# A change to a kernel

A Trainium2 kernel in Tile for eight cores. Each change is traced through the code before it is run; then its result is given, and at the end why.

## The inputs

From the reference program:

~~~python
kernel_name = 'mk_sandwich_d1_jaxref_r8_aa481d'
_drawn_inputs = setup_float32
def setup_float32(seed: int=0):
    np.random.seed(seed)
    _w = jnp.asarray
    def _L0_attn_setup():
        import jax, jax.numpy as jnp
        import numpy as np
        B, N, C = (2, 256, 128)
        H = 16
        D = C // H
        key = jax.random.key(0)
        ks = jax.random.split(key, 5)
        s = 0.02
        return {'x': jax.random.normal(ks[0], (B, N, C), dtype=jnp.float32), 'qkv_w': jax.random.normal(ks[1], (C, 3 * C), dtype=jnp.float32) * s, 'qkv_b': jax.random.normal(ks[2], (3 * C,), dtype=jnp.float32) * s, 'proj_w': jax.random.normal(ks[3], (C, C), dtype=jnp.float32) * s, 'proj_b': jax.random.normal(ks[4], (C,), dtype=jnp.float32) * s}
    _L0_attn_in = _L0_attn_setup()
    def _L0_ffn_setup():
        import jax, jax.numpy as jnp
        import numpy as np
        D_IN, D_HID = (128, 512)
        def _ternary(key, shape):
            return jax.random.randint(key, shape, -1, 2).astype(jnp.float32)
        def _tlin(x, w, s):
            return jnp.einsum('bsi,oi->bso', x, w) * s
        key = jax.random.key(0)
        ks = jax.random.split(key, 12)
        inv = lambda fan: 1.0 / np.sqrt(fan).astype(np.float32)
        return {'x': jax.random.normal(ks[0], (4, 256, D_IN), dtype=jnp.float32), 'w1_w': _ternary(ks[1], (D_HID, D_IN)), 'w1_s': jax.random.uniform(ks[2], (D_HID,), dtype=jnp.float32) * inv(D_IN), 'w2_w': _ternary(ks[3], (D_HID, D_IN)), 'w2_s': jax.random.uniform(ks[4], (D_HID,), dtype=jnp.float32) * inv(D_IN), 'h1_w': _ternary(ks[5], (D_HID, D_HID)), 'h1_s': jax.random.uniform(ks[6], (D_HID,), dtype=jnp.float32) * inv(D_HID), 'h2_w': _ternary(ks[7], (D_HID, D_HID)), 'h2_s': jax.random.uniform(ks[8], (D_HID,), dtype=jnp.float32) * inv(D_HID), 'w3_w': _ternary(ks[9], (D_IN, D_HID)), 'w3_s': jax.random.uniform(ks[10], (D_IN,), dtype=jnp.float32) * inv(D_HID)}
    _L0_ffn_in = _L0_ffn_setup()
    _d = {'L0_attn_x': _L0_attn_in['x'], 'L0_attn_qkv_w': _L0_attn_in['qkv_w'], 'L0_attn_qkv_b': _L0_attn_in['qkv_b'], 'L0_attn_proj_w': _L0_attn_in['proj_w'], 'L0_attn_proj_b': _L0_attn_in['proj_b'], 'L0_ffn_w1_w': _L0_ffn_in['w1_w'], 'L0_ffn_w1_s': _L0_ffn_in['w1_s'], 'L0_ffn_w2_w': _L0_ffn_in['w2_w'], 'L0_ffn_w2_s': _L0_ffn_in['w2_s'], 'L0_ffn_h1_w': _L0_ffn_in['h1_w'], 'L0_ffn_h1_s': _L0_ffn_in['h1_s'], 'L0_ffn_h2_w': _L0_ffn_in['h2_w'], 'L0_ffn_h2_s': _L0_ffn_in['h2_s'], 'L0_ffn_w3_w': _L0_ffn_in['w3_w'], 'L0_ffn_w3_s': _L0_ffn_in['w3_s']}
    _x0 = _d['L0_attn_x']
    _d['L0_attn_x'] = jax.random.normal(jax.random.fold_in(jax.random.key(0), 1), (16, 512, 128), dtype=_x0.dtype)
    del _x0
    return _d
def setup_float32(seed=0):
    import zlib
    import numpy as np
    out = dict(_drawn_inputs(seed))
    spreads = {}
    factors = {}
    for name, (base, spread) in spreads.items():
        noise = np.random.default_rng([zlib.crc32(name.encode()), seed]).standard_normal(out[name].shape)
        drawn = base * np.exp(spread * noise) if base else spread * noise
        out[name] = jnp.asarray(drawn.astype(out[name].dtype))
    for name, factor in factors.items():
        out[name] = (out[name] * factor).astype(out[name].dtype)
    return out
def setup_inputs():
    return {k: jnp.asarray(v).astype(jnp.bfloat16) for k, v in setup_float32(0).items()}
~~~

## The kernel

This version passes the check below.

~~~python
import numpy as np
import concourse.bass as bass
import concourse.tile as tile
from concourse import mybir
from concourse.libnrt import PhysicalAddress
from concourse.replica_groups import get_cc_xor_peer_info
from concourse.libnrt import get_dma_mask_from_physical, logical_to_physical_core_id
from concourse.masks import make_identity
F32 = mybir.dt.float32
BF = mybir.dt.bfloat16
I32 = mybir.dt.int32
AF = mybir.ActivationFunctionType
OP = mybir.AluOpType
ET = mybir.EngineType
AX = mybir.AxisListType
P = 128
C = 128
H = 16
D = 8
EPS = 1e-5
SCALE = float(D) ** -0.5
SAFE = 70.0
UNITS = ((0, 0, (0, 1)), (0, 1, (0, 1)), (1, 0, (0, 1)), (1, 1, (0, 1)))
SB = 3
MB = 1
def input_shard_spec():
    return {"L0_attn_x": (("core_a", "core_b", "hbm"), None, None)}
def kernel(tc, ins, outs):
    nc = tc.nc
    x_in = ins["L0_attn_x"]
    out = outs[0]
    import contextlib
    es = contextlib.ExitStack()
    with es:
        cst = es.enter_context(tc.sbuf_pool(name="cst", bufs=1))
        wk = es.enter_context(tc.sbuf_pool(name="wk", bufs=3))
        ptp = es.enter_context(tc.sbuf_pool(name="ptp", bufs=6))
        ps_s = es.enter_context(tc.psum_pool(name="ps_s", bufs=SB))
        ps_o = es.enter_context(tc.psum_pool(name="ps_o", bufs=1))
        ps_m = es.enter_context(tc.psum_pool(name="ps_m", bufs=MB))
        es.enter_context(tc.manual_schedule(engines={ET.Activation}))
        x_sb = [cst.tile([P, 2, 2, C], BF, name=f"x{b}") for b in range(2)]
        wqkv = cst.tile([P, 384], BF, name="wqkv")
        brow0 = cst.tile([1, 384], BF, name="brow0")
        bvB = cst.tile([P, 128], BF, name="bvB")
        pbB = cst.tile([P, 128], BF, name="pbB")
        projw = cst.tile([P, 128], BF, name="projw")
        qkvb = ins["L0_attn_qkv_b"]
        nc.sync.dma_start(out=x_sb[0][:], in_=x_in[0, :, :].rearrange("(u p t) c -> p u t c", u=2, t=2))
        nc.scalar.dma_start(out=wqkv[:], in_=ins["L0_attn_qkv_w"][:, :])
        nc.scalar.dma_start(out=brow0[:], in_=qkvb[:].unsqueeze(0))
        nc.sync.dma_start(out=x_sb[1][:], in_=x_in[1, :, :].rearrange("(u p t) c -> p u t c", u=2, t=2))
        nc.gpsimd.dma_start(out=bvB[:], in_=qkvb[256:384].unsqueeze(0).broadcast_to([P, 128]))
        nc.gpsimd.dma_start(out=pbB[:], in_=ins["L0_attn_proj_b"][:].unsqueeze(0).broadcast_to([P, 128]))
        wnat = {}
        snat = {}
        for nm, o, i in (("w1", 512, 128), ("w2", 512, 128), ("h1", 512, 512), ("h2", 512, 512), ("w3", 128, 512)):
            oc = o // P
            wnat[nm] = cst.tile([P, oc, i], BF, name=f"wn_{nm}")
            snat[nm] = cst.tile([P, oc], BF, name=f"sn_{nm}")
            nc.sync.dma_start(out=wnat[nm][:], in_=ins[f"L0_ffn_{nm}_w"][:, :].rearrange("(p oc) i -> p oc i", oc=oc))
            nc.sync.dma_start(out=snat[nm][:], in_=ins[f"L0_ffn_{nm}_s"][:].rearrange("(p oc) -> p oc", oc=oc))
            if nm == "w2":
                nc.sync.dma_start(out=projw[:], in_=ins["L0_attn_proj_w"][:, :])
        ident = cst.tile([P, P], BF, name="ident")
        make_identity(nc, ident[:])
        nhalf = cst.tile([P, 4], F32, name="nhalf")
        nc.gpsimd.memset(nhalf[:], -0.5)
        one1 = cst.tile([1, 1], BF, name="one1")
        nc.vector.memset(one1[:], 1.0)
        onec = cst.tile([P, 1], BF, name="onec")
        nc.vector.memset(onec[:], 1.0)
        wqk = cst.tile([P, 2, 4, P], BF, name="wqk")
        nc.vector.memset(wqk[:], 0.0)
        brow = cst.tile([1, 2, 4, P], BF, name="brow")
        nc.vector.memset(brow[:], 0.0)
        nc.vector.memset(brow[:, 1, :, :].rearrange("p j (i e) -> p (j i) e", i=4)[:, :, D:D + 1], 1.0)
        negmax = [cst.tile([P, 4, 512], BF, name=f"negmax{b}") for b in range(2)]
        vaug = [cst.tile([P, 4, H, D + 1], BF, name=f"vaug{b}") for b in range(2)]
        for b in range(2):
            nc.vector.memset(negmax[b][:], 0.0)
            nc.vector.memset(vaug[b][:, :, :, D:D + 1], 1.0)
        def rstd_of(mv, n):
            r = wk.tile([P, n, 1], F32, name="rs")
            ve = wk.tile([P, n, 1], F32, name="ve")
            nc.gpsimd.tensor_scalar(ve[:], mv[:, :, 1:2], EPS, None, op0=OP.add)
            nc.gpsimd.tensor_tensor(r[:], ve[:], nhalf[:, 0:n].unsqueeze(2), op=OP.pow)
            return r
        def stats(srcs):
            n = len(srcs)
            st = wk.tile([P, n, 6], F32, name="st")
            mv = wk.tile([P, n, 2], F32, name="mv")
            for k, s in enumerate(srcs):
                nc.vector.bn_stats(st[:, k, :], s)
            for k in range(n):
                nc.vector.bn_aggr(mv[:, k, :], st[:, k, :])
            return mv, rstd_of(mv, n)
        def layer_norm(b):
            mv, r = stats([x_sb[b][:, u, t, :] for u in range(2) for t in range(2)])
            xn = cst.tile([P, 4, C], BF, name=f"xn{b}")
            for k in range(4):
                eng = nc.gpsimd if k % 2 else nc.vector
                eng.tensor_scalar(xn[:, k, :], x_sb[b][:, k // 2, k % 2, :], mv[:, k, 0:1], r[:, k, :], op0=OP.subtract, op1=OP.mult)
            return xn
        xn = [None, None]
        xn[0] = layer_norm(0)
        for s in range(2):
            nc.scalar.copy(
                wqk[:, s, :, :].rearrange("p j (i e) -> p j i e", i=4)[:, :, :, 0:D],
                wqkv[:, s * 128:(s + 1) * 128].rearrange("p (j i e) -> p j i e", j=4, i=4),
            )
        wsq = cst.tile([P, 256], BF, name="wsq")
        nc.scalar.activation(wsq[:], wqkv[:, 0:256], AF.Square)
        bsq = cst.tile([1, 256], BF, name="bsq")
        nc.scalar.activation(bsq[:], brow0[:, 0:256], AF.Square)
        for s in range(2):
            nc.scalar.copy(
                brow[:, s, :, :].rearrange("p j (i e) -> p j i e", i=4)[:, :, :, 0:D],
                brow0[:, s * 128:(s + 1) * 128].rearrange("p (j i e) -> p j i e", j=4, i=4),
            )
        cps = ps_m.tile([1, 256], F32, name="m")
        nc.tensor.matmul(cps[:], lhsT=onec[:], rhs=wsq[:], start=True, stop=False)
        nc.tensor.matmul(cps[:], lhsT=one1[:], rhs=bsq[:], start=False, stop=True)
        hn = cst.tile([1, 32], F32, name="hn")
        nc.vector.tensor_reduce(hn[:], cps[:].rearrange("p (g e) -> p g e", e=D), axis=AX.X, op=OP.add)
        hp = cst.tile([1, 16], F32, name="hp")
        nc.vector.tensor_tensor(hp[:], hn[:, 0:16], hn[:, 16:32], op=OP.mult)
        hm = cst.tile([1, 1], F32, name="hm")
        nc.vector.reduce_max(hm[:], hp[:], axis=AX.X)
        flag = cst.tile([1, 1], I32, name="flag")
        limit = (SAFE / (129.0 * SCALE)) ** 2
        nc.vector.tensor_scalar(flag[:], hm[:], limit, None, op0=OP.is_gt)
        unsafe = nc.values_load(flag[0:1, 0:1], engines=[ET.PE, ET.DVE], min_val=0, max_val=1)
        bcol = cst.tile([P, 8], F32, name="bcol")
        bps = ps_m.tile([P, 8], F32, name="m")
        for s in range(2):
            for j in range(4):
                nc.tensor.matmul(bps[:, s * 4 + j:s * 4 + j + 1], lhsT=brow[:, s, j, :], rhs=one1[:], start=True, stop=True)
        nc.vector.tensor_copy(bcol[:], bps[:])
        qT = [[cst.tile([P, 512], BF, name=f"qT{b}{j}") for j in range(4)] for b in range(2)]
        kT = [[cst.tile([P, 512], BF, name=f"kT{b}{j}") for j in range(4)] for b in range(2)]
        def transposed(b):
            tp = ps_m.tile([P, 512], BF, name="m")
            for k in range(4):
                nc.tensor.transpose(tp[:, k * P:(k + 1) * P], xn[b][:, k, :], ident[:])
            xnT = wk.tile([P, 512], BF, name="xnT")
            nc.vector.tensor_copy(xnT[:], tp[:])
            return xnT
        def qk(b, j, xnT, kact=False, slow=False):
            pq = ps_s.tile([P, 2, 512], F32, name="s")
            for s in range(2):
                nc.tensor.matmul(pq[:, s, :], lhsT=wqk[:, s, j, :], rhs=xnT[:], start=True, stop=True)
            if slow:
                nc.vector.tensor_scalar(qT[b][j][:], pq[:, 0, :], bcol[:, j:j + 1], None, op0=OP.add)
            else:
                nc.vector.scalar_tensor_tensor(qT[b][j][:], pq[:, 0, :], bcol[:, j:j + 1], negmax[b][:, j, :], op0=OP.add, op1=OP.add)
            if kact:
                nc.scalar.activation(kT[b][j][:], pq[:, 1, :], AF.Identity, bias=bcol[:, 4 + j:5 + j])
            else:
                nc.vector.tensor_scalar(kT[b][j][:], pq[:, 1, :], bcol[:, 4 + j:5 + j], None, op0=OP.add)
        def vproj(b, xnT):
            pv = ps_m.tile([P, 512], F32, name="m")
            for k in range(4):
                nc.tensor.matmul(pv[:, k * P:(k + 1) * P], lhsT=xnT[:, k * P:(k + 1) * P], rhs=wqkv[:, 256:384], start=True, stop=True)
            nc.vector.tensor_tensor(
                vaug[b][:, :, :, 0:D], pv[:].rearrange("p (k h e) -> p k h e", k=4, e=D),
                bvB[:].rearrange("p (h e) -> p h e", e=D).unsqueeze(1).broadcast_to([P, 4, H, D]), op=OP.add)
        def row_max(b):
            with tc.If(unsafe):
                xnT = transposed(b)
                for j in range(4):
                    qk(b, j, xnT, slow=True)
                mx = wk.tile([P, 4, 4, 4], F32, name="mx")
                for j in range(4):
                    for t in range(4):
                        for ip in range(2):
                            ps = ps_s.tile([P, 2, 512], F32, name="s")
                            for k in range(2):
                                i = ip * 2 + k
                                nc.tensor.matmul(ps[:, k, :], lhsT=qT[b][j][32 * i:32 * i + 32, t * P:(t + 1) * P],
                                                 rhs=kT[b][j][32 * i:32 * i + 32, :], start=True, stop=True, tile_position=(32 * i, 0))
                            nc.vector.reduce_max(mx[:, t, j, ip * 2:ip * 2 + 2], ps[:], axis=AX.X)
                for j in range(4):
                    mp = wk.tile([P, 4, P], BF, name="mp")
                    nc.vector.memset(mp[:], 0.0)
                    nc.vector.tensor_scalar(mp[:].rearrange("p t (i e) -> p t i e", i=4)[:, :, :, D], mx[:, :, j, :], -1.0, None, op0=OP.mult)
                    tp = ps_m.tile([P, 512], BF, name="m")
                    for t in range(4):
                        nc.tensor.transpose(tp[:, t * P:(t + 1) * P], mp[:, t, :], ident[:])
                    nc.vector.tensor_copy(negmax[b][:, j, :], tp[:])
        wT = {}
        wS = {}
        def scale_weight(nm, mul=1.0):
            w, s = wnat[nm], snat[nm]
            oc, i = w.shape[1], w.shape[2]
            ws = cst.tile([P, oc, i], BF, name=f"ws_{nm}")
            sf = cst.tile([P, oc], F32, name=f"sf_{nm}")
            nc.gpsimd.tensor_scalar(sf[:], s[:], mul, None, op0=OP.mult)
            for a in range(oc):
                nc.gpsimd.tensor_scalar(ws[:, a, :], w[:, a, :], sf[:, a:a + 1], None, op0=OP.mult)
            wS[nm] = ws
            wT[nm] = cst.tile([P, i // P, oc, P], BF, name=f"wT_{nm}")
        def turn_weight(nm, g):
            ws = wS[nm]
            oc, i = ws.shape[1], ws.shape[2]
            ic = i // P
            blocks = [(k, a) for k in range(ic) for a in range(oc)][g * 4:g * 4 + 4]
            flat = wT[nm][:].rearrange("p k a o -> p (k a o)")
            tp = ps_m.tile([P, 4 * P], BF, name="m")
            for n, (k, a) in enumerate(blocks):
                src = ws[:, a, :].rearrange("p (m c) -> p c m", c=ic)[:, k, :] if ic > 1 else ws[:, a, :]
                nc.tensor.transpose(tp[:, n * P:(n + 1) * P], src, ident[:])
            nc.vector.tensor_copy(flat[:, g * 4 * P:(g * 4 + len(blocks)) * P], tp[:, 0:len(blocks) * P])
        NU = len(UNITS)
        nq = [P * len(ts) for _, _, ts in UNITS]
        po = {}
        groups = []
        for u in range(NU):
            nk = 512 // nq[u]
            for j in range(4):
                for k in range(0, 4, nk):
                    groups.append((u, j, list(range(k, k + nk))))
        first = {u: min(g for g, x in enumerate(groups) if x[0] == u) for u in range(NU)}
        def scores(g):
            u, j, ks = groups[g]
            b, qh, ts = UNITS[u]
            q0 = qh * 256 + ts[0] * P
            n = nq[u]
            ps = [ps_s.tile([P, 2, len(ks), n], F32, name="s") for _ in range(2)]
            for x, kt in enumerate(ks):
                for i in range(4):
                    nc.tensor.matmul(ps[i // 2][:, i % 2, x, :], lhsT=kT[b][j][32 * i:32 * i + 32, kt * P:(kt + 1) * P],
                                     rhs=qT[b][j][32 * i:32 * i + 32, q0:q0 + n],
                                     start=True, stop=True, tile_position=(32 * i, 0))
            pts = []
            for c in range(2):
                pt = ptp.tile([P, 2, len(ks), n], BF, name="pt")
                nc.scalar.activation(pt[:], ps[c][:], AF.Exp, scale=SCALE)
                pts.append(pt)
            return pts
        def av(g, pts):
            u, j, ks = groups[g]
            b, qh, ts = UNITS[u]
            begin = g == first[u]
            if begin:
                po[u] = ps_o.tile([P, len(ts), H, D + 1], F32, name="o")
            for i in range(4):
                for x, kt in enumerate(ks):
                    for t in range(len(ts)):
                        nc.tensor.matmul(po[u][:, t, 4 * j + i, :], lhsT=pts[i // 2][:, i % 2, x, t * P:(t + 1) * P],
                                         rhs=vaug[b][:, kt, 4 * j + i, :],
                                         start=begin, stop=(kt == 3), skip_group_check=True)
                        begin = False
        x1 = [cst.tile([P, len(UNITS[u][2]), C], F32, name=f"x1_{u}") for u in range(NU)]
        xn2T = [cst.tile([P, nq[u]], BF, name=f"xn2T{u}") for u in range(NU)]
        def xpart(u):
            b, qh, ts = UNITS[u]
            return x_sb[b][:, qh, ts[0]:ts[-1] + 1, :]
        def post(u):
            n = len(UNITS[u][2])
            rec = wk.tile([P, n, H, 1], F32, name="rec")
            nc.vector.reciprocal(rec[:], po[u][:, :, :, D:D + 1])
            o_sb = wk.tile([P, n, H, D], BF, name="o_sb")
            nc.vector.tensor_tensor(o_sb[:], po[u][:, :, :, 0:D], rec[:].broadcast_to([P, n, H, D]), op=OP.mult)
            tp = ps_m.tile([P, n * P], BF, name="m")
            for t in range(n):
                nc.tensor.transpose(tp[:, t * P:(t + 1) * P], o_sb[:, t, :, :].rearrange("p h e -> p (h e)"), ident[:])
            oT = wk.tile([P, n * P], BF, name="oT")
            nc.vector.tensor_copy(oT[:], tp[:])
            pp = ps_m.tile([P, n, C], F32, name="m")
            for t in range(n):
                nc.tensor.matmul(pp[:, t, :], lhsT=oT[:, t * P:(t + 1) * P], rhs=projw[:], start=True, stop=True)
            a = wk.tile([P, n, C], F32, name="a")
            nc.vector.tensor_tensor(a[:], pp[:], pbB[:].unsqueeze(1).broadcast_to([P, n, C]), op=OP.add)
            mv, r = stats([a[:, t, :] for t in range(n)])
            for t in range(n):
                nc.vector.tensor_scalar(a[:, t, :], a[:, t, :], mv[:, t, 0:1], r[:, t, :], op0=OP.subtract, op1=OP.mult)
            nc.vector.tensor_tensor(x1[u][:], a[:], xpart(u), op=OP.add)
            mv, r = stats([x1[u][:, t, :] for t in range(n)])
            xn2 = wk.tile([P, n, C], BF, name="xn2")
            for t in range(n):
                nc.vector.tensor_scalar(xn2[:, t, :], x1[u][:, t, :], mv[:, t, 0:1], r[:, t, :], op0=OP.subtract, op1=OP.mult)
            tp = ps_m.tile([P, n * P], BF, name="m")
            for t in range(n):
                nc.tensor.transpose(tp[:, t * P:(t + 1) * P], xn2[:, t, :], ident[:])
            nc.vector.tensor_copy(xn2T[u][:], tp[:])
        def bufs(nm, dt=BF):
            return [cst.tile([P, 4, nq[u]], dt, name=f"{nm}{u}") for u in range(NU)]
        a_sb, th, us, gT, hp1, hp2, h1, h2 = (bufs("a"), bufs("th", F32), bufs("us"), bufs("gT"), bufs("hp1"), bufs("hp2"), bufs("h1"), bufs("h2"))
        yo = [cst.tile([P, len(UNITS[u][2]), C], BF, name=f"yo{u}") for u in range(NU)]
        def layer(w, u, src, lo=0, hi=4):
            ic = wT[w].shape[1]
            if (hi - lo) * nq[u] > 512:
                ps = ps_s.tile([P, hi - lo, nq[u]], F32, name="s")
            else:
                ps = ps_m.tile([P, hi - lo, nq[u]], F32, name="m")
            for o in range(lo, hi):
                for i in range(ic):
                    nc.tensor.matmul(ps[:, o - lo, :], lhsT=wT[w][:, i, o, :], rhs=src(i), start=(i == 0), stop=(i == ic - 1))
            return ps
        def ffn_w1(u, direct=False):
            ps = layer("w1", u, lambda i: xn2T[u][:])
            if direct:
                for h in range(2):
                    sl = slice(2 * h, 2 * h + 2)
                    nc.scalar.activation(th[u][:, sl, :], ps[:, sl, :], AF.Tanh, scale=0.5)
                    nc.vector.scalar_tensor_tensor(us[u][:, sl, :], th[u][:, sl, :], 1.0, ps[:, sl, :], op0=OP.add, op1=OP.mult)
            else:
                nc.vector.tensor_copy(a_sb[u][:], ps[:])
        def tanh(u):
            nc.scalar.activation(th[u][:], a_sb[u][:], AF.Tanh, scale=0.5)
        def ffn_w2(u, direct=False):
            if not direct:
                nc.vector.scalar_tensor_tensor(us[u][:], th[u][:], 1.0, a_sb[u][:], op0=OP.add, op1=OP.mult)
            ps = layer("w2", u, lambda i: xn2T[u][:])
            for h in range(2):
                sl = slice(2 * h, 2 * h + 2)
                nc.vector.tensor_tensor(gT[u][:, sl, :], ps[:, sl, :], us[u][:, sl, :], op=OP.mult)
        def ffn_h(u, n, h, direct=False):
            w, src, pre, dst = (("h1", gT, hp1, h1), ("h2", h1, hp2, h2))[n - 1]
            if direct:
                if h:
                    return
                ps = layer(w, u, lambda i: src[u][:, i, :])
                for h in range(2):
                    sl = slice(2 * h, 2 * h + 2)
                    nc.scalar.activation(dst[u][:, sl, :], ps[:, sl, :], AF.Gelu)
            else:
                sl = slice(2 * h, 2 * h + 2)
                ps = layer(w, u, lambda i: src[u][:, i, :], 2 * h, 2 * h + 2)
                nc.vector.tensor_copy(pre[u][:, sl, :], ps[:])
        def gelu(u, n):
            pre, dst = ((hp1, h1), (hp2, h2))[n - 1]
            nc.scalar.activation(dst[u][:], pre[u][:], AF.Gelu)
        def ffn_out(u):
            n = len(UNITS[u][2])
            py = ps_m.tile([P, n, C], F32, name="m")
            for t in range(n):
                for i in range(4):
                    nc.tensor.matmul(py[:, t, :], lhsT=h2[u][:, i, t * P:(t + 1) * P], rhs=wT["w3"][:, i, 0, :], start=(i == 0), stop=(i == 3))
            mv, r = stats([py[:, t, :] for t in range(n)])
            y = wk.tile([P, n, C], F32, name="y")
            for t in range(n):
                nc.vector.tensor_scalar(y[:, t, :], py[:, t, :], mv[:, t, 0:1], r[:, t, :], op0=OP.subtract, op1=OP.mult)
            nc.vector.tensor_tensor(yo[u][:], y[:], x1[u][:], op=OP.add)
        gath = [cst.tile([P, 8, len(UNITS[u][2]), C], BF, name=f"gath{u}") for u in range(NU)]
        out_v = out.rearrange("(r b) (q p t) c -> p r b q t c", b=2, q=2, t=2)
        cch = []
        def open_cc():
            for u in range(NU):
                nc.gpsimd.memset(gath[u][:], 0.0)
            cch.append(es.enter_context(tc.collective(replica_groups=[list(range(8))], shared_outs=[g[:] for g in gath], sems=NU)))
        def send(u):
            b, qh, ts = UNITS[u]
            cc = cch[0]
            sem = cc.sems[u]
            for arm in tc.SwitchCoreId([ET.Pool], n=128):
                rank = arm.logical % 8
                root = arm.logical - rank
                rp = PhysicalAddress.from_phys(logical_to_physical_core_id(root, arm.node_id_4), node_id=arm.node_id_4)
                if rank == 0:
                    cc.wait_entry_barrier(synchronizes=[gath[u][:]])
                    nc.gpsimd.tensor_copy(gath[u][:, 0, :, :], yo[u][:])
                    tot = 0
                    for r in range(1, 8):
                        sp = logical_to_physical_core_id(root + r, arm.node_id_4)
                        tot += bin(get_dma_mask_from_physical(sp, rp.phys)).count("1")
                    cc.wait_inc(sem, tot, acquire=[gath[u][:]])
                else:
                    mask = get_dma_mask_from_physical(arm.pa.phys, rp.phys)
                    cc.remote_dma(gath[u][:, rank, :, :], yo[u][:], remote_sem=sem, pid=rp.pnc, routing_id=rp.rid, dma_engine_mask=mask)
            nc.sync.dma_start(out=out_v[:, :, b, qh, ts[0]:ts[-1] + 1, :], in_=gath[u][:])
        row_max(0)
        xnT0 = transposed(0)
        qk(0, 0, xnT0, kact=True)
        vproj(0, xnT0)
        for j in range(1, 4):
            qk(0, j, xnT0)
        hooks = {}
        def hook(g, *fs):
            hooks.setdefault(g, []).extend(fs)
        xnTs = {}
        def qkv1a():
            xn[1] = layer_norm(1)
        def qkv1b():
            row_max(1)
            xnTs[1] = transposed(1)
        hook(0, lambda: scale_weight("w1"), lambda: scale_weight("w2", 0.5))
        hook(1, qkv1a)
        hook(2, qkv1b, open_cc)
        hook(3, lambda: qk(1, 0, xnTs[1]), lambda: scale_weight("h1"))
        hook(4, lambda: vproj(1, xnTs[1]), lambda: qk(1, 1, xnTs[1]))
        hook(5, lambda: turn_weight("w1", 0), lambda: turn_weight("w2", 0))
        hook(6, lambda: turn_weight("h1", 0), lambda: turn_weight("h1", 1), lambda: scale_weight("h2"))
        hook(7, lambda: turn_weight("h1", 2), lambda: turn_weight("h1", 3), lambda: scale_weight("w3"))
        hook(10, lambda: qk(1, 2, xnTs[1]))
        hook(11, lambda: qk(1, 3, xnTs[1]))
        hook(14, lambda: turn_weight("h2", 0), lambda: turn_weight("h2", 1))
        hook(16, lambda: turn_weight("h2", 2), lambda: turn_weight("h2", 3))
        hook(18, lambda: turn_weight("w3", 0))
        for u in range(3):
            s = 8 * u
            hook(s + 8, lambda u=u: post(u))
            hook(s + 12, lambda u=u: ffn_w1(u))
            hook(s + 15, lambda u=u: tanh(u), lambda u=u: ffn_w2(u))
            hook(s + 17, lambda u=u: ffn_h(u, 1, 0))
            hook(s + 18, lambda u=u: ffn_h(u, 1, 1))
        hook(28, lambda: gelu(0, 1), lambda: gelu(1, 1))
        for u in range(2):
            for h in range(2):
                hook(28 + 2 * u + h, lambda u=u, h=h: ffn_h(u, 2, h))
        prev = None
        n = len(groups)
        for g in range(n):
            pts = scores(g)
            if prev is not None:
                av(g - 1, prev)
            prev = pts
            for f in hooks.get(g, []):
                f()
        av(n - 1, prev)
        post(3)
        for k in sorted(hooks):
            if k >= n:
                for f in hooks[k]:
                    f()
        ffn_w1(3, direct=True)
        ffn_w2(3, direct=True)
        gelu(0, 2)
        gelu(1, 2)
        gelu(2, 1)
        for h in range(2):
            ffn_h(2, 2, h, direct=True)
        for u in range(2):
            ffn_out(u)
        for h in range(2):
            ffn_h(3, 1, h, direct=True)
        ffn_out(2)
        for h in range(2):
            ffn_h(3, 2, h, direct=True)
        for u in range(3):
            send(u)
        ffn_out(3)
        send(3)
~~~

## The check

Each version is built for the chip and then run in the instruction-level simulator with its race detector on. The run must end, and the outputs must be finite and agree with the reference within bounds. A version can fail by a data race, a semaphore race, a deadlock, NaN or inf, wrong values, a read of memory that it has not written, or a refusal by the build. The simulator fills memory that was never written with NaN and refuses most reads of bytes that still belong to an earlier tile. Tile gives a tile its slot at its first write; tiles of one tag take their slots in the order in which the code first writes them, while other ready work may be reordered; a deadlock over slots is found when the kernel is built. The race detector takes semaphore waits and drains, with what follows from them, as order. Queue order serves between TensorE's matmuls and transposes, except in the row-tile case below; on another engine it does not order a compute instruction's write after an earlier compute instruction's read, whatever the distance. It also counts as data races, when nothing orders them, two engines on one PSUM bank and 32-partition quadrant, reads included; two matmuls from different row tiles of one tiling mode into one bank and quadrant; and two Pool instructions in which different Q7 cores both read or both write the same 16 partitions, the cores being counted from each operand's start partition. A wait on an engine's compute instruction covers its earlier compute instructions. Most reads of SBUF or PSUM bytes last written under another tensor's name are refused, padding included.

## Change 1, to the kernel above

~~~diff
--- before.py
+++ after.py
@@ -21,8 +21,7 @@
 SCALE = float(D) ** -0.5
 SAFE = 70.0
 UNITS = ((0, 0, (0, 1)), (0, 1, (0, 1)), (1, 0, (0, 1)), (1, 1, (0, 1)))
-SB = 3
-MB = 1
+BUDGET = 1150
 def input_shard_spec():
     return {"L0_attn_x": (("core_a", "core_b", "hbm"), None, None)}
 def kernel(tc, ins, outs):
@@ -34,11 +33,10 @@
     with es:
         cst = es.enter_context(tc.sbuf_pool(name="cst", bufs=1))
         wk = es.enter_context(tc.sbuf_pool(name="wk", bufs=3))
-        ptp = es.enter_context(tc.sbuf_pool(name="ptp", bufs=6))
-        ps_s = es.enter_context(tc.psum_pool(name="ps_s", bufs=SB))
-        ps_o = es.enter_context(tc.psum_pool(name="ps_o", bufs=1))
-        ps_m = es.enter_context(tc.psum_pool(name="ps_m", bufs=MB))
-        es.enter_context(tc.manual_schedule(engines={ET.Activation}))
+        ptp = es.enter_context(tc.sbuf_pool(name="ptp", bufs=8))
+        ps_s = es.enter_context(tc.psum_pool(name="ps_s", bufs=3))
+        ps_m = es.enter_context(tc.psum_pool(name="ps_m", bufs=2))
+        es.enter_context(tc.manual_schedule(engines={ET.Activation, ET.PE}))
         x_sb = [cst.tile([P, 2, 2, C], BF, name=f"x{b}") for b in range(2)]
         wqkv = cst.tile([P, 384], BF, name="wqkv")
         brow0 = cst.tile([1, 384], BF, name="brow0")
@@ -48,10 +46,10 @@
         qkvb = ins["L0_attn_qkv_b"]
         nc.sync.dma_start(out=x_sb[0][:], in_=x_in[0, :, :].rearrange("(u p t) c -> p u t c", u=2, t=2))
         nc.scalar.dma_start(out=wqkv[:], in_=ins["L0_attn_qkv_w"][:, :])
-        nc.scalar.dma_start(out=brow0[:], in_=qkvb[:].unsqueeze(0))
+        nc.sync.dma_start(out=brow0[:], in_=qkvb[:].unsqueeze(0))
         nc.sync.dma_start(out=x_sb[1][:], in_=x_in[1, :, :].rearrange("(u p t) c -> p u t c", u=2, t=2))
-        nc.gpsimd.dma_start(out=bvB[:], in_=qkvb[256:384].unsqueeze(0).broadcast_to([P, 128]))
-        nc.gpsimd.dma_start(out=pbB[:], in_=ins["L0_attn_proj_b"][:].unsqueeze(0).broadcast_to([P, 128]))
+        nc.sync.dma_start(out=bvB[:], in_=qkvb[256:384].unsqueeze(0).broadcast_to([P, 128]))
+        nc.sync.dma_start(out=pbB[:], in_=ins["L0_attn_proj_b"][:].unsqueeze(0).broadcast_to([P, 128]))
         wnat = {}
         snat = {}
         for nm, o, i in (("w1", 512, 128), ("w2", 512, 128), ("h1", 512, 512), ("h2", 512, 512), ("w3", 128, 512)):
@@ -68,6 +66,8 @@
         nc.gpsimd.memset(nhalf[:], -0.5)
         one1 = cst.tile([1, 1], BF, name="one1")
         nc.vector.memset(one1[:], 1.0)
+        warm = cst.tile([1, 1], F32, name="warm")
+        nc.scalar.activation(warm[:], one1[:], AF.Exp)
         onec = cst.tile([P, 1], BF, name="onec")
         nc.vector.memset(onec[:], 1.0)
         wqk = cst.tile([P, 2, 4, P], BF, name="wqk")
@@ -78,13 +78,14 @@
         negmax = [cst.tile([P, 4, 512], BF, name=f"negmax{b}") for b in range(2)]
         vaug = [cst.tile([P, 4, H, D + 1], BF, name=f"vaug{b}") for b in range(2)]
         for b in range(2):
-            nc.vector.memset(negmax[b][:], 0.0)
+            nc.gpsimd.memset(negmax[b][:].rearrange("p j q -> p (j q)").bitcast(F32), 0.0)
             nc.vector.memset(vaug[b][:, :, :, D:D + 1], 1.0)
+        pows = []
         def rstd_of(mv, n):
             r = wk.tile([P, n, 1], F32, name="rs")
             ve = wk.tile([P, n, 1], F32, name="ve")
             nc.gpsimd.tensor_scalar(ve[:], mv[:, :, 1:2], EPS, None, op0=OP.add)
-            nc.gpsimd.tensor_tensor(r[:], ve[:], nhalf[:, 0:n].unsqueeze(2), op=OP.pow)
+            pows.append(nc.gpsimd.tensor_tensor(r[:], ve[:], nhalf[:, 0:n].unsqueeze(2), op=OP.pow))
             return r
         def stats(srcs):
             n = len(srcs)
@@ -99,20 +100,19 @@
             mv, r = stats([x_sb[b][:, u, t, :] for u in range(2) for t in range(2)])
             xn = cst.tile([P, 4, C], BF, name=f"xn{b}")
             for k in range(4):
-                eng = nc.gpsimd if k % 2 else nc.vector
-                eng.tensor_scalar(xn[:, k, :], x_sb[b][:, k // 2, k % 2, :], mv[:, k, 0:1], r[:, k, :], op0=OP.subtract, op1=OP.mult)
+                nc.vector.tensor_scalar(xn[:, k, :], x_sb[b][:, k // 2, k % 2, :], mv[:, k, 0:1], r[:, k, :], op0=OP.subtract, op1=OP.mult)
             return xn
         xn = [None, None]
         xn[0] = layer_norm(0)
+        wsq = cst.tile([P, 256], BF, name="wsq")
+        nc.scalar.activation(wsq[:], wqkv[:, 0:256], AF.Square)
+        bsq = cst.tile([1, 256], BF, name="bsq")
+        nc.scalar.activation(bsq[:], brow0[:, 0:256], AF.Square)
         for s in range(2):
             nc.scalar.copy(
                 wqk[:, s, :, :].rearrange("p j (i e) -> p j i e", i=4)[:, :, :, 0:D],
                 wqkv[:, s * 128:(s + 1) * 128].rearrange("p (j i e) -> p j i e", j=4, i=4),
             )
-        wsq = cst.tile([P, 256], BF, name="wsq")
-        nc.scalar.activation(wsq[:], wqkv[:, 0:256], AF.Square)
-        bsq = cst.tile([1, 256], BF, name="bsq")
-        nc.scalar.activation(bsq[:], brow0[:, 0:256], AF.Square)
         for s in range(2):
             nc.scalar.copy(
                 brow[:, s, :, :].rearrange("p j (i e) -> p j i e", i=4)[:, :, :, 0:D],
@@ -146,18 +146,17 @@
             xnT = wk.tile([P, 512], BF, name="xnT")
             nc.vector.tensor_copy(xnT[:], tp[:])
             return xnT
-        def qk(b, j, xnT, kact=False, slow=False):
-            pq = ps_s.tile([P, 2, 512], F32, name="s")
-            for s in range(2):
-                nc.tensor.matmul(pq[:, s, :], lhsT=wqk[:, s, j, :], rhs=xnT[:], start=True, stop=True)
-            if slow:
-                nc.vector.tensor_scalar(qT[b][j][:], pq[:, 0, :], bcol[:, j:j + 1], None, op0=OP.add)
+        def qk(b, j, which, xnT, act=False, slow=False):
+            ps = ps_m.tile([P, 512], F32, name="m")
+            nc.tensor.matmul(ps[:], lhsT=wqk[:, which, j, :], rhs=xnT[:], start=True, stop=True)
+            bias = bcol[:, which * 4 + j:which * 4 + j + 1]
+            dst = (qT, kT)[which][b][j]
+            if act:
+                nc.scalar.activation(dst[:], ps[:], AF.Identity, bias=bias)
+            elif which == 0 and not slow:
+                nc.vector.scalar_tensor_tensor(dst[:], ps[:], bias, negmax[b][:, j, :], op0=OP.add, op1=OP.add)
             else:
-                nc.vector.scalar_tensor_tensor(qT[b][j][:], pq[:, 0, :], bcol[:, j:j + 1], negmax[b][:, j, :], op0=OP.add, op1=OP.add)
-            if kact:
-                nc.scalar.activation(kT[b][j][:], pq[:, 1, :], AF.Identity, bias=bcol[:, 4 + j:5 + j])
-            else:
-                nc.vector.tensor_scalar(kT[b][j][:], pq[:, 1, :], bcol[:, 4 + j:5 + j], None, op0=OP.add)
+                nc.vector.tensor_scalar(dst[:], ps[:], bias, None, op0=OP.add)
         def vproj(b, xnT):
             pv = ps_m.tile([P, 512], F32, name="m")
             for k in range(4):
@@ -169,7 +168,8 @@
             with tc.If(unsafe):
                 xnT = transposed(b)
                 for j in range(4):
-                    qk(b, j, xnT, slow=True)
+                    qk(b, j, 0, xnT, slow=True)
+                    qk(b, j, 1, xnT, slow=True)
                 mx = wk.tile([P, 4, 4, 4], F32, name="mx")
                 for j in range(4):
                     for t in range(4):
@@ -220,7 +220,6 @@
             for j in range(4):
                 for k in range(0, 4, nk):
                     groups.append((u, j, list(range(k, k + nk))))
-        first = {u: min(g for g, x in enumerate(groups) if x[0] == u) for u in range(NU)}
         def scores(g):
             u, j, ks = groups[g]
             b, qh, ts = UNITS[u]
@@ -238,38 +237,43 @@
                 nc.scalar.activation(pt[:], ps[c][:], AF.Exp, scale=SCALE)
                 pts.append(pt)
             return pts
-        def av(g, pts):
-            u, j, ks = groups[g]
+        o_sb = [cst.tile([P, len(UNITS[u][2]), H, D], BF, name=f"o_sb{u}") for u in range(NU)]
+        def av(u, j, parts):
             b, qh, ts = UNITS[u]
-            begin = g == first[u]
-            if begin:
-                po[u] = ps_o.tile([P, len(ts), H, D + 1], F32, name="o")
-            for i in range(4):
-                for x, kt in enumerate(ks):
-                    for t in range(len(ts)):
-                        nc.tensor.matmul(po[u][:, t, 4 * j + i, :], lhsT=pts[i // 2][:, i % 2, x, t * P:(t + 1) * P],
-                                         rhs=vaug[b][:, kt, 4 * j + i, :],
-                                         start=begin, stop=(kt == 3), skip_group_check=True)
-                        begin = False
+            n = len(ts)
+            po = ps_m.tile([P, n, 4, D + 1], F32, name="m")
+            begin = True
+            for ks, pts in parts:
+                for i in range(4):
+                    for x, kt in enumerate(ks):
+                        for t in range(n):
+                            nc.tensor.matmul(po[:, t, i, :], lhsT=pts[i // 2][:, i % 2, x, t * P:(t + 1) * P],
+                                             rhs=vaug[b][:, kt, 4 * j + i, :],
+                                             start=begin, stop=(kt == 3), skip_group_check=True)
+                            begin = False
+            rec = wk.tile([P, n, 4, 1], F32, name="rec")
+            nc.vector.reciprocal(rec[:], po[:, :, :, D:D + 1])
+            nc.vector.tensor_tensor(o_sb[u][:, :, 4 * j:4 * j + 4, :], po[:, :, :, 0:D], rec[:].broadcast_to([P, n, 4, D]), op=OP.mult)
         x1 = [cst.tile([P, len(UNITS[u][2]), C], F32, name=f"x1_{u}") for u in range(NU)]
         xn2T = [cst.tile([P, nq[u]], BF, name=f"xn2T{u}") for u in range(NU)]
         def xpart(u):
             b, qh, ts = UNITS[u]
             return x_sb[b][:, qh, ts[0]:ts[-1] + 1, :]
-        def post(u):
+        oT = [cst.tile([P, nq[u]], BF, name=f"oT{u}") for u in range(NU)]
+        xn2 = [cst.tile([P, len(UNITS[u][2]), C], BF, name=f"xn2_{u}") for u in range(NU)]
+        def post_turn(u, src, dst):
             n = len(UNITS[u][2])
-            rec = wk.tile([P, n, H, 1], F32, name="rec")
-            nc.vector.reciprocal(rec[:], po[u][:, :, :, D:D + 1])
-            o_sb = wk.tile([P, n, H, D], BF, name="o_sb")
-            nc.vector.tensor_tensor(o_sb[:], po[u][:, :, :, 0:D], rec[:].broadcast_to([P, n, H, D]), op=OP.mult)
             tp = ps_m.tile([P, n * P], BF, name="m")
             for t in range(n):
-                nc.tensor.transpose(tp[:, t * P:(t + 1) * P], o_sb[:, t, :, :].rearrange("p h e -> p (h e)"), ident[:])
-            oT = wk.tile([P, n * P], BF, name="oT")
-            nc.vector.tensor_copy(oT[:], tp[:])
+                nc.tensor.transpose(tp[:, t * P:(t + 1) * P], src(t), ident[:])
+            nc.vector.tensor_copy(dst[:], tp[:])
+        def post1(u):
+            post_turn(u, lambda t: o_sb[u][:, t, :, :].rearrange("p h e -> p (h e)"), oT[u])
+        def post2(u):
+            n = len(UNITS[u][2])
             pp = ps_m.tile([P, n, C], F32, name="m")
             for t in range(n):
-                nc.tensor.matmul(pp[:, t, :], lhsT=oT[:, t * P:(t + 1) * P], rhs=projw[:], start=True, stop=True)
+                nc.tensor.matmul(pp[:, t, :], lhsT=oT[u][:, t * P:(t + 1) * P], rhs=projw[:], start=True, stop=True)
             a = wk.tile([P, n, C], F32, name="a")
             nc.vector.tensor_tensor(a[:], pp[:], pbB[:].unsqueeze(1).broadcast_to([P, n, C]), op=OP.add)
             mv, r = stats([a[:, t, :] for t in range(n)])
@@ -277,61 +281,54 @@
                 nc.vector.tensor_scalar(a[:, t, :], a[:, t, :], mv[:, t, 0:1], r[:, t, :], op0=OP.subtract, op1=OP.mult)
             nc.vector.tensor_tensor(x1[u][:], a[:], xpart(u), op=OP.add)
             mv, r = stats([x1[u][:, t, :] for t in range(n)])
-            xn2 = wk.tile([P, n, C], BF, name="xn2")
-            for t in range(n):
-                nc.vector.tensor_scalar(xn2[:, t, :], x1[u][:, t, :], mv[:, t, 0:1], r[:, t, :], op0=OP.subtract, op1=OP.mult)
-            tp = ps_m.tile([P, n * P], BF, name="m")
-            for t in range(n):
-                nc.tensor.transpose(tp[:, t * P:(t + 1) * P], xn2[:, t, :], ident[:])
-            nc.vector.tensor_copy(xn2T[u][:], tp[:])
+            for t in range(n):
+                nc.vector.tensor_scalar(xn2[u][:, t, :], x1[u][:, t, :], mv[:, t, 0:1], r[:, t, :], op0=OP.subtract, op1=OP.mult)
+        def post3(u):
+            post_turn(u, lambda t: xn2[u][:, t, :], xn2T[u])
         def bufs(nm, dt=BF):
             return [cst.tile([P, 4, nq[u]], dt, name=f"{nm}{u}") for u in range(NU)]
-        a_sb, th, us, gT, hp1, hp2, h1, h2 = (bufs("a"), bufs("th", F32), bufs("us"), bufs("gT"), bufs("hp1"), bufs("hp2"), bufs("h1"), bufs("h2"))
+        a_sb, th, us, gT, hp1, h1, h2 = (bufs("a"), bufs("th", F32), bufs("us"), bufs("gT"), bufs("hp1"), bufs("h1"), bufs("h2"))
         yo = [cst.tile([P, len(UNITS[u][2]), C], BF, name=f"yo{u}") for u in range(NU)]
-        def layer(w, u, src, lo=0, hi=4):
+        def rows(u):
+            w = min(4, 512 // nq[u])
+            return [slice(o, o + w) for o in range(0, 4, w)]
+        def layer(w, u, src, sl, pool=None):
             ic = wT[w].shape[1]
-            if (hi - lo) * nq[u] > 512:
-                ps = ps_s.tile([P, hi - lo, nq[u]], F32, name="s")
+            n = sl.stop - sl.start
+            if pool is ps_s:
+                ps = ps_s.tile([P, n, nq[u]], F32, name="s")
             else:
-                ps = ps_m.tile([P, hi - lo, nq[u]], F32, name="m")
-            for o in range(lo, hi):
+                ps = ps_m.tile([P, n, nq[u]], F32, name="m")
+            for o in range(sl.start, sl.stop):
                 for i in range(ic):
-                    nc.tensor.matmul(ps[:, o - lo, :], lhsT=wT[w][:, i, o, :], rhs=src(i), start=(i == 0), stop=(i == ic - 1))
+                    nc.tensor.matmul(ps[:, o - sl.start, :], lhsT=wT[w][:, i, o, :], rhs=src(i), start=(i == 0), stop=(i == ic - 1))
             return ps
-        def ffn_w1(u, direct=False):
-            ps = layer("w1", u, lambda i: xn2T[u][:])
-            if direct:
-                for h in range(2):
-                    sl = slice(2 * h, 2 * h + 2)
-                    nc.scalar.activation(th[u][:, sl, :], ps[:, sl, :], AF.Tanh, scale=0.5)
-                    nc.vector.scalar_tensor_tensor(us[u][:, sl, :], th[u][:, sl, :], 1.0, ps[:, sl, :], op0=OP.add, op1=OP.mult)
-            else:
-                nc.vector.tensor_copy(a_sb[u][:], ps[:])
+        def ffn_w1(u, sl):
+            ps = layer("w1", u, lambda i: xn2T[u][:], sl)
+            nc.vector.tensor_copy(a_sb[u][:, sl, :], ps[:])
         def tanh(u):
             nc.scalar.activation(th[u][:], a_sb[u][:], AF.Tanh, scale=0.5)
-        def ffn_w2(u, direct=False):
-            if not direct:
-                nc.vector.scalar_tensor_tensor(us[u][:], th[u][:], 1.0, a_sb[u][:], op0=OP.add, op1=OP.mult)
-            ps = layer("w2", u, lambda i: xn2T[u][:])
-            for h in range(2):
-                sl = slice(2 * h, 2 * h + 2)
-                nc.vector.tensor_tensor(gT[u][:, sl, :], ps[:, sl, :], us[u][:, sl, :], op=OP.mult)
-        def ffn_h(u, n, h, direct=False):
-            w, src, pre, dst = (("h1", gT, hp1, h1), ("h2", h1, hp2, h2))[n - 1]
-            if direct:
-                if h:
-                    return
-                ps = layer(w, u, lambda i: src[u][:, i, :])
-                for h in range(2):
-                    sl = slice(2 * h, 2 * h + 2)
-                    nc.scalar.activation(dst[u][:, sl, :], ps[:, sl, :], AF.Gelu)
-            else:
-                sl = slice(2 * h, 2 * h + 2)
-                ps = layer(w, u, lambda i: src[u][:, i, :], 2 * h, 2 * h + 2)
-                nc.vector.tensor_copy(pre[u][:, sl, :], ps[:])
-        def gelu(u, n):
-            pre, dst = ((hp1, h1), (hp2, h2))[n - 1]
-            nc.scalar.activation(dst[u][:], pre[u][:], AF.Gelu)
+            nc.vector.scalar_tensor_tensor(us[u][:], th[u][:], 1.0, a_sb[u][:], op0=OP.add, op1=OP.mult)
+        def ffn_w1_direct(u):
+            ps = layer("w1", u, lambda i: xn2T[u][:], slice(0, 4), ps_s)
+            for sl in rows(u):
+                nc.scalar.activation(th[u][:, sl, :], ps[:, sl, :], AF.Tanh, scale=0.5)
+                nc.vector.scalar_tensor_tensor(us[u][:, sl, :], th[u][:, sl, :], 1.0, ps[:, sl, :], op0=OP.add, op1=OP.mult)
+        def ffn_w2(u, sl, pool=None):
+            ps = layer("w2", u, lambda i: xn2T[u][:], sl, pool)
+            for r in rows(u):
+                if r.start >= sl.start and r.stop <= sl.stop:
+                    nc.vector.tensor_tensor(gT[u][:, r, :], ps[:, r.start - sl.start:r.stop - sl.start, :], us[u][:, r, :], op=OP.mult)
+        def ffn_h1(u, sl):
+            ps = layer("h1", u, lambda i: gT[u][:, i, :], sl)
+            nc.vector.tensor_copy(hp1[u][:, sl, :], ps[:])
+        def gelu1(u):
+            nc.scalar.activation(h1[u][:], hp1[u][:], AF.Gelu)
+        def ffn_h_direct(u, n):
+            w, src, dst = (("h1", gT, h1), ("h2", h1, h2))[n - 1]
+            ps = layer(w, u, lambda i: src[u][:, i, :], slice(0, 4), ps_s)
+            for sl in rows(u):
+                nc.scalar.activation(dst[u][:, sl, :], ps[:, sl, :], AF.Gelu)
         def ffn_out(u):
             n = len(UNITS[u][2])
             py = ps_m.tile([P, n, C], F32, name="m")
@@ -347,8 +344,6 @@
         out_v = out.rearrange("(r b) (q p t) c -> p r b q t c", b=2, q=2, t=2)
         cch = []
         def open_cc():
-            for u in range(NU):
-                nc.gpsimd.memset(gath[u][:], 0.0)
             cch.append(es.enter_context(tc.collective(replica_groups=[list(range(8))], shared_outs=[g[:] for g in gath], sems=NU)))
         def send(u):
             b, qh, ts = UNITS[u]
@@ -370,75 +365,120 @@
                     mask = get_dma_mask_from_physical(arm.pa.phys, rp.phys)
                     cc.remote_dma(gath[u][:, rank, :, :], yo[u][:], remote_sem=sem, pid=rp.pnc, routing_id=rp.rid, dma_engine_mask=mask)
             nc.sync.dma_start(out=out_v[:, :, b, qh, ts[0]:ts[-1] + 1, :], in_=gath[u][:])
+        n = len(groups)
+        end = [max(g for g in range(n) if groups[g][0] == u) for u in range(NU)]
+        fills = []
+        acts = {}
+        def fill(g, cols, f):
+            fills.append((g, len(fills), cols, f))
+        def pump(g):
+            now[0] = g
+            left[0] = min(left[0], 0) + BUDGET
+            fills.sort(key=lambda x: x[:2])
+            while fills and fills[0][0] <= g and left[0] > 0:
+                _, _, cols, f = fills.pop(0)
+                left[0] -= cols
+                f()
+        left = [0]
         row_max(0)
         xnT0 = transposed(0)
-        qk(0, 0, xnT0, kact=True)
-        vproj(0, xnT0)
-        for j in range(1, 4):
-            qk(0, j, xnT0)
-        hooks = {}
-        def hook(g, *fs):
-            hooks.setdefault(g, []).extend(fs)
+        qk(0, 0, 0, xnT0)
+        qk(0, 0, 1, xnT0, act=True)
         xnTs = {}
-        def qkv1a():
+        def ln1():
             xn[1] = layer_norm(1)
-        def qkv1b():
+            with tc.issue_after(pows[1].ins):
+                for u in range(NU):
+                    nc.gpsimd.memset(gath[u][:].rearrange("p r t c -> p (r t c)").bitcast(F32), 0.0)
+            scale_weight("w1")
+            scale_weight("w2", 0.5)
+            scale_weight("h1")
+            scale_weight("h2")
+            scale_weight("w3")
+        def start1():
             row_max(1)
             xnTs[1] = transposed(1)
-        hook(0, lambda: scale_weight("w1"), lambda: scale_weight("w2", 0.5))
-        hook(1, qkv1a)
-        hook(2, qkv1b, open_cc)
-        hook(3, lambda: qk(1, 0, xnTs[1]), lambda: scale_weight("h1"))
-        hook(4, lambda: vproj(1, xnTs[1]), lambda: qk(1, 1, xnTs[1]))
-        hook(5, lambda: turn_weight("w1", 0), lambda: turn_weight("w2", 0))
-        hook(6, lambda: turn_weight("h1", 0), lambda: turn_weight("h1", 1), lambda: scale_weight("h2"))
-        hook(7, lambda: turn_weight("h1", 2), lambda: turn_weight("h1", 3), lambda: scale_weight("w3"))
-        hook(10, lambda: qk(1, 2, xnTs[1]))
-        hook(11, lambda: qk(1, 3, xnTs[1]))
-        hook(14, lambda: turn_weight("h2", 0), lambda: turn_weight("h2", 1))
-        hook(16, lambda: turn_weight("h2", 2), lambda: turn_weight("h2", 3))
-        hook(18, lambda: turn_weight("w3", 0))
-        for u in range(3):
-            s = 8 * u
-            hook(s + 8, lambda u=u: post(u))
-            hook(s + 12, lambda u=u: ffn_w1(u))
-            hook(s + 15, lambda u=u: tanh(u), lambda u=u: ffn_w2(u))
-            hook(s + 17, lambda u=u: ffn_h(u, 1, 0))
-            hook(s + 18, lambda u=u: ffn_h(u, 1, 1))
-        hook(28, lambda: gelu(0, 1), lambda: gelu(1, 1))
-        for u in range(2):
-            for h in range(2):
-                hook(28 + 2 * u + h, lambda u=u, h=h: ffn_h(u, 2, h))
-        prev = None
-        n = len(groups)
+            open_cc()
+        fill(0, 0, ln1)
+        for j in (2, 3):
+            for w in range(2):
+                fill(j - 2, 512, lambda j=j, w=w: qk(0, j, w, xnT0))
+        fill(4, 512, start1)
+        fill(5, 512, lambda: vproj(1, xnTs[1]))
+        for j in range(4):
+            for w in range(2):
+                fill(5 + 2 * j, 512, lambda j=j, w=w: qk(1, j, w, xnTs[1]))
+        for k, (nm, g) in enumerate([("w1", 0), ("w2", 0)] + [("h1", g) for g in range(4)] + [("h2", g) for g in range(4)] + [("w3", 0)]):
+            fill(8 + k if k < 6 else 14 + k, 512, lambda nm=nm, g=g: turn_weight(nm, g))
+        now = [0]
+        def later(lag, cols, f):
+            fill(now[0] + lag, cols, f)
+        def chain(u):
+            def c2():
+                post2(u)
+                later(4, 256, c3)
+            def c3():
+                post3(u)
+                if u < NU - 2:
+                    for k, sl in enumerate(rows(u)):
+                        later(1, 512, lambda k=k, sl=sl: c4(k, sl))
+            def c4(k, sl):
+                ffn_w1(u, sl)
+                if k + 1 == len(rows(u)):
+                    acts.setdefault(now[0] + 2, []).append(lambda: tanh(u))
+                    for r in rows(u):
+                        later(4, 512, lambda r=r: ffn_w2(u, r))
+                    for h, r in enumerate(rows(u)):
+                        later(5 + h, 2048, lambda r=r: ffn_h1(u, r))
+            def c1():
+                post1(u)
+                later(1, 256, c2)
+            fill(end[u] + 1, 256, c1)
+        for u in range(NU - 1):
+            chain(u)
+        parts = []
+        pend = scores(0)
+        qk(0, 1, 0, xnT0)
+        qk(0, 1, 1, xnT0)
+        vproj(0, xnT0)
         for g in range(n):
-            pts = scores(g)
-            if prev is not None:
-                av(g - 1, prev)
-            prev = pts
-            for f in hooks.get(g, []):
+            u, j, ks = groups[g]
+            parts.append((ks, pend))
+            if g + 1 < n:
+                pend = scores(g + 1)
+            for f in acts.get(g, []):
                 f()
-        av(n - 1, prev)
-        post(3)
-        for k in sorted(hooks):
-            if k >= n:
-                for f in hooks[k]:
-                    f()
-        ffn_w1(3, direct=True)
-        ffn_w2(3, direct=True)
-        gelu(0, 2)
-        gelu(1, 2)
-        gelu(2, 1)
-        for h in range(2):
-            ffn_h(2, 2, h, direct=True)
-        for u in range(2):
+            if g + 1 == n or groups[g + 1][:2] != (u, j):
+                av(u, j, parts)
+                parts = []
+            pump(g)
+        m, z = NU - 2, NU - 1
+        while fills or any(k >= n for k in acts):
+            now[0] += 1
+            for f in acts.pop(now[0], []):
+                f()
+            fills.sort(key=lambda x: x[:2])
+            while fills and fills[0][0] <= now[0]:
+                fills.pop(0)[3]()
+        ffn_w1_direct(m)
+        post1(z)
+        ffn_w2(m, slice(0, 4), ps_s)
+        post2(z)
+        for u in range(m):
+            gelu1(u)
+        for u in range(m):
+            ffn_h_direct(u, 2)
+        ffn_h_direct(m, 1)
+        for u in range(m):
             ffn_out(u)
-        for h in range(2):
-            ffn_h(3, 1, h, direct=True)
-        ffn_out(2)
-        for h in range(2):
-            ffn_h(3, 2, h, direct=True)
-        for u in range(3):
+        post3(z)
+        ffn_w1_direct(z)
+        ffn_h_direct(m, 2)
+        ffn_w2(z, slice(0, 4), ps_s)
+        ffn_h_direct(z, 1)
+        ffn_out(m)
+        ffn_h_direct(z, 2)
+        for u in range(z):
             send(u)
-        ffn_out(3)
-        send(3)
+        ffn_out(z)
+        send(z)
~~~

### Trace

1. Hunks, in diff order.
- Constants: `SB`, `MB` go, `BUDGET = 1150` comes.
- Pools: `ptp` 6 to 8, `ps_s` 3, `ps_m` 1 to 2, `ps_o` removed; PE joins `manual_schedule`.
- `brow0`, `bvB`, `pbB` loads move to sync.
- `warm` Exp on one element is added.
- `negmax` memsets move to Pool through an F32 view; `pows` records each pow.
- `layer_norm` is all Vector; Square is placed before the copies.
- `qk` handles one of q/k per call in `ps_m`.
- `av` takes (u, j, parts), a `ps_m` accumulator per j, and normalises into `o_sb[u]`.
- `post` splits in three; `oT`, `xn2` are constants; `hp2` goes.
- The FFN functions take slices and an optional pool.
- `gath` memsets move from `open_cc` to `ln1`.
- Hooks become a budgeted `fills` list, an `acts` table and a new tail.

2. Space. Tag "s" is 4 KiB, two banks, times 3 = 6; tag "m" is at most 2 KiB, times 2 = 2. That makes exactly 8 banks. The largest "m" tiles are `[P, 512]` F32 and `layer`'s `[P, 2, 256]` F32, 2048 B each; `po` is 2·4·9·4 = 288 B. In SBUF, `o_sb`, `oT`, `xn2` add 6 KiB and `ptp` 4 KiB, while `hp2` frees 8 KiB and the three wk tags 4.5 KiB. It fits.

3. Names. Does anything still use `first`, `ps_o` or `hp2`? `av` now has a local `po` and its own `begin`; `bufs` returns seven lists for seven names. `now` is assigned below `pump`, yet before the first call `pump(0)`. `row_max` calls `qk(b, j, 0, xnT, slow=True)` and `qk(b, j, 1, ...)`, matching `qk(b, j, which, xnT, ...)`; both run only PE and DVE, the engines for which `unsafe` was loaded. No name is dangling.

4. Moved loads and new operands. The broadcast loads copy BF to BF, with no cast, transpose or accumulate, so an HWDGE queue is allowed; the Trainium skill's DMA page says a source may repeat. `warm` reads `one1` after its memset. `negmax` flattens to 2048 BF = 1024 F32 and `gath` to 8·2·128 = 2048 BF = 1024 F32, whole words; zero has the same bits in both dtypes. Pool touches SBUF only there. In `qk`, the PSUM tile is the only PSUM tensor input, with `bias` and `negmax` in SBUF.

5. `av` flags. For j = 0, parts are ks [0,1] and [2,3]. The first matmul (i=0, kt=0, t=0) has start=True and clears the bank; every other one has start=False. For t=1 and i=1..3 the bits are clear, so the first write overwrites; kt = 1, 2, 3 then add. Nothing else starts in that bank while the tile lives, since two live tiles do not share a bank. Each j gets a new tile and a new start, and `4 * j:4 * j + 4` over j = 0..3 fills all 16 heads. The sums come out right.

6. Main loop. n = 256 per unit gives nk = 2, 8 groups per unit, 32 groups, `end` = [7, 15, 23, 31]. Before the loop q/k of j = 0, 1 and `vproj(0)` are issued. Trip 0: scores(1) (j=0), then `pump(0)` runs `ln1` and both qk of j=2: 1150 − 1024 = 126 left. Trip 1: scores(2), `av(0,0)`, then qk of j=3. Trip 3 issues scores(4), the first j=2 group, and trip 5 scores(6), the first j=3 group. Writers precede readers.

7. Is batch 1 ready at trip 15, which issues scores(16)? pump(4) runs `start1`. pump(5) runs vproj and qk(1,0) twice: 638, 126, −386. pump(7) runs qk(1,1). pump(8): w1 turn, then c1. pump(9): qk(1,2) twice, w2 turn, left −386, so c2 slips. pump(10): 764, c2, h1 turn 0, left −4. pump(11): qk(1,3) twice and h1 turn 1. All eight qk are issued by trip 11, in time for scores(16).

8. The sort key uses `len(fills)`, which repeats after pops. Can a tie reverse a dependence? c2 gets index 16 at g=9, tying with the w2 turn, but those are independent. Every dependent stage has a strictly larger g: c1→c2 +1, →c3 +4, →c4 +1, tanh at +2 in `acts`, w2 at +4, h1 at +5 and +6. For unit 0: c3 in pump(14), both c4 in pump(15), tanh at 17, w2 at 19. Both c4 are appended consecutively, so k=0 runs before k=1. The w1, w2 and h1 turns (8 to 13) sort ahead of their readers. The list is safe.

9. Backlog and tail. An h1 fill costs 2048, so later work slips past trip 31. After `pump(31)` the while loop counts from 32 without a budget, pops `acts` first, and continues while fills or keys ≥ 32 remain. A tanh registered at pump(30) or (31) has key 32 or 33, so it is not lost. h2 turns (20 to 23) and w3 (24) have drained before `ffn_h_direct(u, 2)` and `ffn_out`. Unit 2 stops after c3, so `ffn_w1_direct(2)` finds `xn2T`. Unit 3: post1, post2, post3, w1, w2, h1, h2, out, each after its writer; `us[z]` comes from `ffn_w1_direct`.

10. Slot deadlock with PE and ACT both in code order. Outside `tc.If`, a cycle needs some tile whose last access is written in or after the first write that reuses its slot. "m": every tile is consumed inside its own function before the next "m" write; cps is read before bps, and a second slot exists besides. "s": scores fills two and drains them through Exp; each direct layer is drained in its function. "pt": at trip g, live are at most groups g−1, g, g+1, six tiles of eight. "xnT": four tiles; the fourth reuses the one in `row_max(0)`, while xnT0 is last read at pump(1). "mv", "rs", "a": used within one `post2`. All waits point backwards in code, so no cycle appears.

11. Bank conflicts. In scores, `ps[i // 2][:, i % 2, ...]` gives each row tile its own 2 KiB bank, and the slot is reused only after Exp read it. In `ffn_w1_direct`, ACT tanh on bank 1 can run beside DVE on bank 0; on one bank DVE waits for `th`. `ffn_h_direct` has only ACT as reader. `layer` starts two column groups in one bank one after another, so the second clear finds the first finished.

12. `gath` and the collective. `pows[1]` is layer_norm(1)'s pow, as `ln1` is the first fill and only layer_norm(0) ran stats before it. `issue_after` adds order on Pool only; the tile's own dependences remain. The memsets are traced at pump(0), `open_cc` at pump(4) names `gath` in `shared_outs`, and `cc.wait_entry_barrier(synchronizes=[gath[u][:]])` stays. Non-root cores send zeros they wrote. All Pool operands start at partition 0, so cores do not cross.

13. Weighing. No fault was found. The riskiest new access is the `av` accumulator sharing "m" with everything on a PE in code order; `start=begin` and the drain in the same function close it. The remaining doubt is how the builder treats `tc.If` with PE scheduled manually, which the printed lines do not show. The forecast is a pass.

Verdict before the run: it passes the check (chance of passing: 83 in 100).

### Result

The version passed the check.

## Why change 1 passed

A near version read memory that it had not written, or went out of bounds:

~~~text
concourse.bass_interp.WorkerFailure: Worker process crashed during simulation: 1 (exit code 1), 2 (exit code 1), 3 (exit code 1), 4 (exit code 1), 5 (exit code 1), 6 (exit code 1), 7 (exit code 1), 8 (exit code 1)
Worker 1 raised RuntimeError: Attempt to read data for sbuf tensor vaug0_165 (id: 32) accessed memory that's partially uninitialized
(The other workers' errors are in this exception's `raised`, and on stderr.)
~~~

From that version to this one (the hunks that bear on the fault; 4 others are left out):

~~~diff
--- before.py
+++ after.py
@@ -22,5 +22,5 @@
 SAFE = 70.0
 UNITS = ((0, 0, (0, 1)), (0, 1, (0, 1)), (1, 0, (0, 1)), (1, 1, (0, 1)))
-BUDGET = 900
+BUDGET = 1150
 def input_shard_spec():
     return {"L0_attn_x": (("core_a", "core_b", "hbm"), None, None)}
@@ -395,11 +400,8 @@
             xnTs[1] = transposed(1)
             open_cc()
-        fill(0, 512, lambda: qk(0, 1, 0, xnT0))
-        fill(0, 512, lambda: qk(0, 1, 1, xnT0))
         fill(0, 0, ln1)
-        fill(0, 512, lambda: vproj(0, xnT0))
         for j in (2, 3):
             for w in range(2):
-                fill(j - 1, 512, lambda j=j, w=w: qk(0, j, w, xnT0))
+                fill(j - 2, 512, lambda j=j, w=w: qk(0, j, w, xnT0))
         fill(4, 512, start1)
         fill(5, 512, lambda: vproj(1, xnTs[1]))
@@ -409,20 +411,35 @@
         for k, (nm, g) in enumerate([("w1", 0), ("w2", 0)] + [("h1", g) for g in range(4)] + [("h2", g) for g in range(4)] + [("w3", 0)]):
             fill(8 + k if k < 6 else 14 + k, 512, lambda nm=nm, g=g: turn_weight(nm, g))
+        now = [0]
+        def later(lag, cols, f):
+            fill(now[0] + lag, cols, f)
+        def chain(u):
+            def c2():
+                post2(u)
+                later(4, 256, c3)
+            def c3():
+                post3(u)
+                if u < NU - 2:
+                    for k, sl in enumerate(rows(u)):
+                        later(1, 512, lambda k=k, sl=sl: c4(k, sl))
+            def c4(k, sl):
+                ffn_w1(u, sl)
+                if k + 1 == len(rows(u)):
+                    acts.setdefault(now[0] + 2, []).append(lambda: tanh(u))
+                    for r in rows(u):
+                        later(4, 512, lambda r=r: ffn_w2(u, r))
+                    for h, r in enumerate(rows(u)):
+                        later(5 + h, 2048, lambda r=r: ffn_h1(u, r))
+            def c1():
+                post1(u)
+                later(1, 256, c2)
+            fill(end[u] + 1, 256, c1)
         for u in range(NU - 1):
-            e = end[u]
-            fill(e + 1, 256, lambda u=u: post1(u))
-            fill(e + 2, 256, lambda u=u: post2(u))
-            fill(e + 6, 256, lambda u=u: post3(u))
-            if u == NU - 2:
-                continue
-            for h, sl in enumerate(rows(u)):
-                fill(e + 7, 512, lambda u=u, sl=sl: ffn_w1(u, sl))
-            acts.setdefault(e + 9, []).append(lambda u=u: tanh(u))
-            for sl in rows(u):
-                fill(e + 11, 512, lambda u=u, sl=sl: ffn_w2(u, sl))
-            for h, sl in enumerate(rows(u)):
-                fill(e + 12 + h, 2048, lambda u=u, sl=sl: ffn_h1(u, sl))
+            chain(u)
         parts = []
         pend = scores(0)
+        qk(0, 1, 0, xnT0)
+        qk(0, 1, 1, xnT0)
+        vproj(0, xnT0)
         for g in range(n):
             u, j, ks = groups[g]
~~~

The easiest place to break was the first read of `vaug[0]`. `nc.vector.memset(vaug[b][:, :, :, D:D + 1], 1.0)` writes only the ones column. Columns `0:D` come from `vproj`, and `av(0, 0, parts)` reads all nine at trip 1, before that trip's `pump`. Here `vproj(0, xnT0)` stands before `for g in range(n)`, so its write precedes the read in code order whatever the budget.

The near version queued `vproj(0)` as the fourth fill at 0 with `BUDGET = 900`. In pump(0) the two `qk(0, 1, …)` fills take 900 to 388, then to −124, and the loop stops. `ln1` and `vproj(0)` slip to pump(1), which comes after `av(0, 0)` in trip 1. The message fits: `vaug0_165` is "partially uninitialized", with the ones column written and the rest not. It names the tensor but not the reading instruction, which is likely the `av` matmul.

With 1150 the same queue would have left 126 and run `vproj(0)` in pump(0) (not run). The move out of the queue makes the order independent of that count.

The deciding rule, that a read of unwritten memory is refused, comes from the check and the message. The order comes from the code.

On a chip. No chip run of this version is shown, and a pass in the simulator leaves that open.

The trace in hindsight. The forecast was right. Step 6 decided it: it places `vproj(0)` before the loop and `av(0,0)` in trip 1; its budget figures recount, as do those of steps 7 and 8.

Step 12 is false: "Non-root cores send zeros they wrote". They send `yo[u][:]`; the zeros stay in their own `gath`, which the last `nc.sync.dma_start` of `send` stores to their own `out`.

Step 10 is false in "used within one `post2`": `mv` and `rs` also serve `layer_norm` and `ffn_out`, each consumed inside its function.

Step 1's "`layer_norm` is all Vector" holds only for the statistics and the normalising `tensor_scalar`; the add and the pow of `rstd_of` stay on Pool, as step 12 uses.

Step 13's doubt about `tc.If` under manual PE order is settled for the build and this run; whether the guarded branch was taken is not shown.

To carry over. When setup work moves into a budgeted queue, run the budget by hand up to the first consumer's trip, and check whether the consumer stands before or after that trip's pump; a tile partly filled by a memset still needs its other writer first.
